# Four transformer layers with attention and routed expert networks

A Trainium2 kernel in Tile, and a series of changes to it. Each change is traced through the code, then its result is given.

The kernel runs four layers over sixteen blocks of 256 rows by 256 columns, whose rows stay in SBUF as `self.x`. `attention16` and `attention64` are software pipelines: every iteration has eight steps, and a plan string names the pieces of a step, each with the lag that says which block it works on. Side work is queued as closures in `self.sides`, `self.chores`, `self.fetches` and `self.puts`, and the loops pop these queues between the pieces. A `Routed` object scatters rows by indirect DMA into the DRAM tile `sent`; `experts` works through them 128 rows at a time, and the next attention fetches from `results` into `self.turns`. Semaphores follow from the traced reads and writes, so the order in which the closures are called decides what is written before it is read.

## The inputs

The reference program's inputs, by name, type and shape:

~~~text
x: float32 [16, 256, 256]
ctx_1024: float32 [16, 256, 256]
mask_BxS2_ik0: int32 [16, 256]
L0_xattn_Wq: float32 [256, 256]
L0_xattn_Wk: float32 [256, 256]
L0_xattn_Wv: float32 [256, 256]
L0_ffn_Wg: float32 [8, 256]
L0_ffn_ln_scale: float32 [8, 256]
L0_ffn_ln_bias: float32 [8, 256]
L0_ffn_W1: float32 [8, 256, 64]
L0_ffn_b1: float32 [8, 64]
L0_ffn_W2: float32 [8, 64, 256]
L0_ffn_b2: float32 [8, 256]
L1_xattn_w_q: float32 [256, 256]
L1_xattn_w_kv: float32 [256, 512]
L1_xattn_w_proj: float32 [256, 256]
L1_xattn_b_proj: float32 [256]
L1_xattn_g_x: float32 [256]
L1_xattn_b_x: float32 [256]
L1_xattn_g_kv: float32 [256]
L1_xattn_b_kv: float32 [256]
L1_ffn_Wg: float32 [256, 16]
L1_ffn_W1: float32 [16, 256, 1024]
L1_ffn_A1: float32 [16, 256, 16]
L1_ffn_B1: float32 [16, 16, 1024]
L1_ffn_W2: float32 [16, 1024, 256]
L1_ffn_A2: float32 [16, 1024, 16]
L1_ffn_B2: float32 [16, 16, 256]
L2_xattn_Wq: float32 [256, 256]
L2_xattn_bq: float32 [256]
L2_xattn_Wk: float32 [256, 256]
L2_xattn_bk: float32 [256]
L2_xattn_Wv: float32 [256, 256]
L2_xattn_bv: float32 [256]
L2_xattn_Wo: float32 [256, 256]
L2_xattn_bo: float32 [256]
L2_ffn_ln1_w: float32 [256]
L2_ffn_c_attn_w: float32 [256, 768]
L2_ffn_c_proj_w: float32 [256, 256]
L2_ffn_ln2_w: float32 [256]
L2_ffn_router_w: float32 [256, 8]
L2_ffn_w1: float32 [256, 4096]
L2_ffn_w2: float32 [4096, 256]
L3_xattn_g1: float32 [256]
L3_xattn_b1: float32 [256]
L3_xattn_g2: float32 [256]
L3_xattn_b2: float32 [256]
L3_xattn_Wq: float32 [256, 512]
L3_xattn_Wkv: float32 [256, 1024]
L3_xattn_Wout: float32 [512, 256]
L3_xattn_bout: float32 [256]
L3_ffn_weight: float32 [256, 256]
L3_ffn_bias: float32 [256]
~~~

## The kernel

This version passes the check below. Parts that the changes do not touch are left out, as marked.

~~~python
from contextlib import ExitStack, contextmanager
import ml_dtypes
import numpy as np
import concourse.bass as bass
import concourse.tile as tile
from concourse import bass_isa, mybir
F32 = mybir.dt.float32
BF16 = mybir.dt.bfloat16
BF = ml_dtypes.bfloat16
I32 = mybir.dt.int32
U32 = mybir.dt.uint32
AF = mybir.ActivationFunctionType
ALU = mybir.AluOpType
AX = mybir.AxisListType
ALL = {getattr(mybir.EngineType, e) for e in ("PE", "Activation", "DVE", "Pool", "SP")}
DATA = mybir.DependencyInfo(mybir.DependencyClass.Sync, mybir.DependencyReason.DATA)
P = 128
B = 16
S = 256
D = 256
NI = S // P
NC = D // P
NB = 8
BLK = 512
EPS = 1e-5
MASK_FILL = -1e9
CAUSAL_FILL = -1e30
FP8_MAX = 448.0
FAR = 2.0 ** 20
# ... lines 30 to 34 left out
FILL_ROW = 8
HN, HD = 8, 64
class Stack:
    def __init__(self, ctx, tc, aps):
        self.ctx, self.tc, self.nc, self.a = ctx, tc, tc.nc, aps
        pool = lambda name, bufs, **kw: ctx.enter_context(tc.tile_pool(name=name, bufs=bufs, **kw))
# ... lines 41 to 47 left out
        self.sides, self.ps_side = [], None
    def side(self, n=10**6, keep=0):
        for _ in range(min(n, len(self.sides) - keep)):
            self.sides.pop(0)()
    def side_sums(self):
        if self.ps_side is not None:
            return self.tile(self.ps_side, [P, 2, S], "side")
        pool, tag = self.ps_spare
        return self.tile(pool, [P, 2, NI, S], tag)[:, 0]
    def name(self, what):
        self.uid += 1
        return f"{what}_{self.uid}"
    @contextmanager
    def psum(self, big, out, one):
        with ExitStack() as ctx:
            pool = lambda name, bufs: ctx.enter_context(
                self.tc.tile_pool(name=self.name(name), bufs=bufs, space=bass.MemoryType.PSUM)
# ... lines 65 to 67 left out
    def tile(self, pool, shape, tag, dtype=F32):
        return pool.tile(shape, dtype, tag=tag, name=self.name(tag))
    def constants(self):
        nc = self.nc
        self.ident = self.tile(self.keep, [P, P], "ident")
        nc.scalar.dma_start(self.ident, self.a["c_ident"])
        self.ones = self.tile(self.keep, [1, P], "ones")
        nc.vector.memset(self.ones, 1.0)
        self.mhalf = self.tile(self.keep, [P, NI], "mhalf")
        nc.gpsimd.memset(self.mhalf, -0.5)
        self.ident_b = self.loaded("c_ident_b", [P, P], BF16)
        self.sel = self.loaded("c_sel_max", [P, 2, P], BF16)
        self.parts = self.loaded("c_parts", [P, 4, P], BF16)
        self.causal = self.loaded("c_causal", [P, 4, P], BF16)
        self.fill_ones = self.loaded("c_fill_ones", [P, P], BF16)
        self.odd = self.loaded("c_odd", [P, 1])
        self.fill_col = self.loaded("c_fill_col", [P, 1])
        self.sel_col = self.loaded("c_sel_col", [P, 2])
        self.vs = []
        for n in range(3):
            v = self.tile(self.keep, [P, NI, 16, 32], f"v{n}")
            nc.gpsimd.memset(v, 1.0)
            self.vs.append(v)
        self.negs = []
        for n in range(2):
            m = self.tile(self.keep, [P, NI, P], f"neg{n}", BF16)
            nc.vector.memset(m, 0.0)
            r = m.rearrange("p i (j r) -> p i j r", r=32)
            nc.vector.memset(r[:, :, :, FILL_ROW : FILL_ROW + 3], 1.0)
            self.negs.append(m)
        self.spot = self.tile(self.keep, [1, 1], "spot")
    def loaded(self, key, shape, dtype=F32):
        t = self.tile(self.keep, shape, key, dtype)
        self.nc.scalar.dma_start(t, self.a[key])
        return t
    def load_rows(self, first, behind):
        nc = self.nc
        for b in range(first, behind):
            t = self.tile(self.keep, [P, NI, D], f"x{b}")
            nc.sync.dma_start(t, self.a["x"][b].rearrange("(i p) d -> p i d", p=P))
            self.x.append(t)
    def context(self, pool, b):
        t = self.tile(pool, [P, NI, D], "ctx")
        self.nc.sync.dma_start(t, self.a["ctx_1024"][b].rearrange("(i p) d -> p i d", p=P))
        return t
    def column(self, pool, key, n):
        t = self.tile(pool, [P, n], key)
        self.nc.sync.dma_start(t, self.a[key])
        return t
    def row(self, pool, key, n=D):
        t = self.tile(pool, [1, n], key)
        self.nc.sync.dma_start(t, self.a[key])
        return t
    def row_all(self, pool, key, n=D):
        t = self.tile(pool, [P, n], key)
        self.nc.sync.dma_start(t, self.a[key].partition_broadcast(P))
        return t
    def matrix(self, pool, src, tag, n):
        t = self.tile(pool, [P, src.shape[0] // P, n], tag)
        self.nc.sync.dma_start(t, src.rearrange("(c p) n -> p c n", p=P))
        return t
    def mean_var(self, pool, src, tag):
        nc = self.nc
        st = self.tile(pool, [P, NI, nc.vector.BN_STATS_DIM], tag + "st")
        mv = self.tile(pool, [P, NI, nc.vector.BN_AGGR_DIM], tag + "mv")
        for i in range(NI):
            nc.vector.bn_stats(st[:, i, :], src[:, i, :])
        for i in range(NI):
            nc.vector.bn_aggr(mv[:, i, :], st[:, i, :])
        return mv
    def rstd(self, pool, mv, tag, twice=False):
        nc = self.nc
        t = self.tile(pool, [P, NI], tag + "ve")
        r = self.tile(pool, [P, NI], tag + "r")
        if twice:
            nc.gpsimd.tensor_scalar(t, mv[:, :, 1], 1.0 + EPS, EPS * EPS, ALU.mult, ALU.add)
        else:
            nc.gpsimd.tensor_scalar(t, mv[:, :, 1], EPS, None, ALU.add)
        nc.gpsimd.tensor_tensor(r, t, self.mhalf, ALU.pow)
        return r
    def centred(self, pool, src, mv, r, tag):
        t = self.tile(pool, [P, NI, D], tag)
        self.centre(t, src, mv, r)
        return t
    def centre(self, into, src, mv, r):
        for i in range(NI):
            self.nc.vector.tensor_scalar(
                into[:, i, :], src[:, i, :], mv[:, i, 0:1], r[:, i : i + 1], ALU.subtract, ALU.mult
            )
    def transposed(self, src, dst, scale=None, shift=None, ps=None):
        nc = self.nc
        if ps is None:
            ps = self.tile(self.ps_1, [P, NC, S], "ps1")
# ... lines 161 to 173 left out
    PLANS = {
# ... lines 175 to 215 left out
    def attention16(self, plan, *, after=None, **how):
        nc, tc = self.nc, self.tc
        self.how = how
        plan = [[(p[:-2], int(p[-2:])) for p in step.split()] for step in self.PLANS[plan]]
        with ExitStack() as ctx:
            pool = lambda name, bufs: ctx.enter_context(
                tc.tile_pool(name=self.name(name), bufs=bufs, reuse_waits="tile")
            )
            self.att1, self.att, self.att3 = pool("a1", 1), pool("a2", 2), pool("a3", 3)
            self.pTs, self.att6 = pool("a4", 4), pool("a6", 6)
            ctx.enter_context(self.psum(*how.get("banks", (2, 1, 3))))
            self.own, self.inner = how.get("own", False), how.get("inner", False)
            self.is_causal, self.masked = how.get("causal", False), how.get("masked", False)
            self.after, self.ahead, later = after, how.get("ahead"), how.get("later")
            with tc.manual_schedule(engines=ALL):
                work = [{"b": b} for b in range(B)]
                if not (self.own or self.ahead):
                    for b in range(2):
                        work[b]["ctx"] = self.context(self.att, b)
                if "rows" in how:
                    how["rows"]()
                self.ps_spare, self.v_free = (self.ps_big, "psb"), (2,)
                if self.ready:
                    self.ready.standing(self.att1)
                at = lambda b: work[b] if 0 <= b < B else None
                lags = [lag for step in plan for _, lag in step]
                for it in range(-max(lags), B - min(lags)):
                    if self.ready and self.ready.asked <= it + 4 < B:
                        self.fetches += self.ready.fetched(it + 4)
                    for s in range(8):
                        self.scores(at(it), at(it + 1), s)
                        self.side(1 if it < 0 else 10**6 if it < B - 1 else 0)
                        if later is not None and (it, s) == (B - 1, 1):
                            self.sides, self.v_free = later.pieces(), (1, 2)
                        if it >= B - 1 and self.sides:
                            self.side(1)
                        for piece, lag in plan[s]:
                            if piece == "chores":
                                for _ in range(min(3, len(self.chores)) if it >= 0 else 0):
                                    self.chores.pop(0)()
                            elif at(it + lag):
                                getattr(self, "do_" + piece.rstrip("0123"))(at(it + lag), *map(int, piece[len(piece.rstrip("0123")):]))
                        if at(it + 1) or at(it - 2):
                            for jobs in [self.fetches or self.puts] + ([self.puts] if s in (1, 3) else []):
                                if jobs:
                                    if at(it + 1):
                                        self.in_step(at(it + 1), s)
                                    jobs.pop(0)()
                    for go in self.fetches:
                        go()
                    self.fetches = []
                while self.puts:
                    self.puts.pop(0)()
        self.ready = None
    def in_step(self, wm, s):
        t, e, jj = s // 4, s // 2 % 2, s % 2
        self.nc.gpsimd.tensor_copy(self.spot, wm["max"][0:1, t, 0, 2 * (1 - jj), e, 0:1])
    def do_load(self, w):
        b, dma = w["b"], self.nc.sync.dma_start
        if self.ahead:
            w["k"] = self.tile(self.att3, [P, 2, S], "k")
            dma(w["k"], self.ahead.k[b])
            w["v"] = self.vs[b % 3]
            dma(w["v"], self.ahead.v[b])
            if self.masked:
                w["fill"] = self.tile(self.att3, [P, 2, S], "fill", BF16)
                dma(w["fill"], self.ahead.fill[b])
        elif not self.own and b > 1:
            w["ctx"] = self.context(self.att, b)
# ... lines 285 to 305 left out
    def do_turn_x(self, w):
        w["xT"] = self.tile(self.att1, [P, NC, S], "xT")
        self.transposed(w["xn"], w["xT"], self.how.get("q_scale"), self.how.get("q_shift"))
    def do_turn_c(self, w):
        w["cT"] = w["xT"]
        if not self.own:
            w["cT"] = self.tile(self.att1, [P, NC, S], "cT")
            self.transposed(w["ctx"], w["cT"])
    def do_q(self, w, t=None):
# ... lines 315 to 318 left out
        if t == 0:
            w["max"] = self.tile(self.att, [P, 2, NI, 4, 2, 3], "max")
# ... lines 321 to 323 left out
        q, qo = self.tile(self.att3, [P, 2, S], "q"), self.tile(self.att3, [P, 2, S], "qo")
# ... lines 325 to 334 left out
    def do_k(self, w, t):
# ... lines 336 to 339 left out
        k = w["k"] = self.tile(self.att3, [P, 2, S], "k")
# ... lines 341 to 344 left out
    def half(self, w, key, m, src, t):
        if t == 0:
            w[key] = self.tile(self.ps_1, [P, 2, S], "ps1")
# ... lines 348 to 352 left out
    def half_of_rows(self, w, key, src, m, i):
        if i == 0:
            w[key] = self.tile(self.ps_1, [P, NI, D], "ps1")
# ... lines 356 to 372 left out
    def scores(self, we, wm, s):
# ... lines 374 to 377 left out
        if we:
            pe = self.tile(self.ps_big, [P, 2, NI, S], "psb")
        if wm:
            pm = self.tile(self.ps_big, [P, 2, NI, S], "psb")
# ... lines 382 to 418 left out
        if we:
            pT = self.tile(self.pTs, [P, 2, NI, S], "pT")
# ... lines 421 to 451 left out
    def do_negT(self, w, t):
        nc = self.nc
        ps = self.tile(self.ps_1, [P, S], "ps1", BF16)
        for i in range(NI):
            nc.tensor.transpose(ps[:, i * P : (i + 1) * P], self.negs[t][:, i, :], self.ident_b)
        negT = self.tile(self.att3, [P, S], f"negT{t}", BF16)
        nc.scalar.copy(negT, ps)
        w.setdefault("negT", {})[t] = negT
    def do_pv(self, w, g):
        nc, causal = self.nc, self.is_causal
        t, e = divmod(g, 2)
        if e == 0:
            w["po", t] = self.tile(self.ps_o, [P, 2, S], "pso")
# ... lines 465 to 473 left out
        if e == 1:
            uT = self.tile(self.att1, [P, 2, S], "uT")
            nc.scalar.copy(uT, po)
            w["uT", t] = uT
    def do_quotients(self, w, t):
        nc = self.nc
        if t == 0:
            w["o"] = self.tile(self.att1, [P, NI, D], "o")
        ps = self.tile(self.ps_1, [P, NI, 2, P], "ps1")
# ... lines 483 to 486 left out
        inv = self.tile(self.small, [P, NI, 8], "inv")
# ... lines 488 to 490 left out
    def do_turn_o(self, w):
# ... lines 492 to 494 left out
        w["oT"] = self.tile(self.att1, [P, NC, S], "oT")
        self.transposed(w["o"], w["oT"])
    def do_inner(self, w):
        if self.inner:
            w["inner"] = self.centred(self.att, self.x[w["b"]], w["mv"], w["r"], "inner")
    def do_p(self, w, i=None):
# ... lines 501 to 506 left out
        if i == 1:
            rows = w.get("inner", self.x[w["b"]])
            self.nc.vector.tensor_tensor(rows, ps, rows, ALU.add)
    def weights16(self, name, out=True):
        keys = ("wq", "wk", "wv") + (("wo",) if out else ())
        return {k: self.matrix(self.aw, self.a[name + k], k, D) for k in keys}
    PLAN64 = (
        "turn_x+1 turned20-1 scores0+0 turned21-1 largest0+0 r-2 pv1-1 turned30-1",
        "results+2 exponentials0+0 fetch+0",
        "q0+1 load1+1 scores1+0 pv2-1 quotients0+0 largest1+0 exponentials1+0",
        "turned31-1 q1+1 fetch+0 results+2 x_stats+2 r-2",
        "turned00+0 scores2+0 quotients1+0 largest2+0 r-2",
        "scores3+0 exponentials2+0 fetch+0 largest3+0 pv3-1",
        "turned01+0 quotients2+0 p0-1 turned10+0 exponentials3+0 x_norm+2 load0+2 p1-1",
        "chores+0 quotients3+0 turned11+0 pv0+0 r-1 fetch+0",
    )
    def attention64(self, *, after, **how):
        nc, tc = self.nc, self.tc
        self.how, self.after = how, after
        plan = [[(p[:-2], int(p[-2:])) for p in step.split()] for step in self.PLAN64]
        with ExitStack() as ctx:
            pool = lambda name, bufs, **kw: ctx.enter_context(
                tc.tile_pool(name=self.name(name), bufs=bufs, reuse_waits="tile", **kw)
# ... lines 530 to 533 left out
            with tc.manual_schedule(engines=ALL):
                work = [{"b": b, "P": {}, "PT": {}, "oT": None} for b in range(B)]
                at = lambda b: work[b] if 0 <= b < B else None
                self.ps_spare, self.v_free = (self.ps_m, "psm"), (2,)
                self.ready.standing(self.att1)
                for it in range(-3, B + 3):
                    if self.ready.asked <= it + 3 < B:
                        self.fetches += self.ready.fetched(it + 3)
                    for s in range(8):
                        self.side(2 if it < 0 else 10**6)
                        for piece, lag in plan[s]:
                            name = piece.rstrip("0123")
                            if piece == "chores":
                                for _ in range(min(3, len(self.chores))):
                                    self.chores.pop(0)()
# ... lines 549 to 557 left out
    def load64(self, w, t):
        ahead, dma = self.how["ahead"], self.nc.sync.dma_start
        if t == 0:
            w["k"] = self.tile(self.att, [P, 4, S], "k")
# ... lines 562 to 574 left out
    def x_stats64(self, w):
        w["mv"] = self.mean_var(self.att, self.x[w["b"]], "x")
        w["xr"] = self.rstd(self.att, w["mv"], "x", True)
# ... lines 578 to 581 left out
    def turn_x64(self, w):
        w["xT"] = self.tile(self.att1, [P, NC, S], "xT")
        self.transposed(w["xn"], w["xT"], self.how["q_scale"], self.how["q_shift"])
    def half64(self, m, src, t):
        ps = self.tile(self.ps_1, [P, 2, S], "ps1")
# ... lines 587 to 593 left out
    def q64(self, w, t):
        if t == 0:
            w["q"] = self.tile(self.att, [P, 4, S], "q")
            w["sum"], w["neg"] = (self.tile(self.att, [P, 4, 2, NI], n) for n in ("sum", "neg"))
        self.nc.scalar.mul(w["q"][:, 2 * t : 2 * t + 2, :], self.half64(self.how["wq"], w["xT"], t), self.how["scale"])
    def scores64(self, w, t):
        q, k = w["q"], w["k"]
        pm = w["pm", t] = self.tile(self.ps_m, [P, 2, NI, S], "psm")
# ... lines 602 to 607 left out
    def largest64(self, w, t):
        self.nc.vector.tensor_reduce(w["neg"][:, t], w["pm", t], AX.X, ALU.max, negate=True)
    def exponentials64(self, w, t):
        p, pm = self.tile(self.pTs, [P, 2, NI, S], "P"), w.pop(("pm", t))
# ... lines 612 to 618 left out
    def quotients64(self, w, t):
        nc = self.nc
        inv = self.tile(self.small, [P, 2, NI], "inv")
# ... lines 622 to 624 left out
    def turned64(self, w, t, u):
        nc, p = self.nc, w["P"][t]
        if u == 0:
            w["PT"][t] = self.tile(self.att, [P, 2, NI, S], "PT")
        ps = self.tile(self.ps_t, [P, NI, S], "pst")
# ... lines 630 to 633 left out
    def pv64(self, w, t):
        nc = self.nc
        pT = w["PT"].pop(t)
        if t == 0:
            w["oT"] = self.tile(self.att, [P, 4, S], "oT")
        po = self.tile(self.ps_1, [P, S], "ps1")
# ... lines 640 to 646 left out
    def p64(self, w, i):
        nc, xs, wo = self.nc, self.x[w["b"]][:, i, :], self.how["wo"]
        ps = self.tile(self.ps_1, [P, D], "ps1")
# ... lines 650 to 652 left out
    def weights64(self, pool):
        return {k: self.tile(pool, [P, 4 if k == "wo" else NC, D if k == "wo" else HN * HD], k) for k in ("wq", "wk", "wv", "wo")}
# ... lines 655 to 658 left out
    def layer0(self):
        nc, tc, a = self.nc, self.tc, self.a
        with ExitStack() as ctx:
            own = ctx.enter_context(tc.tile_pool(name="l0", bufs=1))
# ... lines 663 to 665 left out
            def weights(one):
                t["w1"] = self.tile(one, [P, NC, 8, 64], "w1")
                for c in range(NC):
                    nc.sync.dma_start(t["w1"][:, c], a["L0_w1"][:, c * P : (c + 1) * P, :].rearrange("e p h -> p e h"))
                for key in ("ls", "lb"):
                    t[key] = self.tile(one, [P, NC, 8], key)
                    nc.sync.dma_start(t[key], a["L0_" + key].rearrange("(c p) e -> p c e", p=P))
                t["b1"] = self.tile(one, [64, 8], "b1")
                nc.sync.dma_start(t["b1"], a["L0_b1"])
                nc.sync.dma_start(r.w2[0:64], a["L0_w2"].rearrange("e h d -> h e d"))
                nc.sync.dma_start(r.w2[64:65], a["L0_b2"])
            def scaled(one):
                both = self.tile(one, [P, 8, NC * 64 + 1], "w1b")
                nc.vector.memset(both, 0.0)
                for c in range(NC):
                    nc.vector.tensor_tensor(
                        both[:, :, c * 64 : (c + 1) * 64], t["w1"][:, c], bcast(t["ls"][:, c], 2, 64), ALU.mult
                    )
                ps = self.tile(self.ps_1, [64, 8], "ps1")
                for e in range(8):
                    for c in range(NC):
                        nc.tensor.matmul(
                            ps[:, e : e + 1], t["w1"][:, c, e, :], t["lb"][:, c, e : e + 1],
                            start=c == 0, stop=c == NC - 1,
                        )
                nc.vector.tensor_tensor(both[0:64, :, NC * 64], ps, t["b1"], ALU.add)
                nc.sync.dma_start(r.w1.rearrange("(e p) n -> p e n", p=P), both)
            def after(b, rows):
                mv = self.mean_var(self.att, rows, "i")
                rs = self.rstd(self.att, mv, "i", True)
                yield
                xn = self.centred(self.att, rows, mv, rs, "rn")
                yield
                yield from r.route(self.att, b, xn)
            self.begin1()
            with tc.tile_pool(name="l0w", bufs=1) as one:
                load = lambda first: lambda: self.load_rows(first, min(first + 4, B))
                clear, *zeros = r.clear(one)
                self.chores += [load(4), r.constants, clear, r.begin, lambda: weights(one), load(8)]
                self.chores += [load(12), self.load1, *zeros]
                for n, fill in enumerate(self.ahead1.fills()):
                    self.chores.insert(8 + 2 * n, fill)
                self.chores.insert(10, lambda: scaled(one))
                self.attention16("L0", relu=True, scale=0.25, after=after, later=self.ahead1, rows=lambda: self.load_rows(1, 4), **w)
            self.next_weights = {k: self.matrix(self.aw, a["L1_" + k], k, D) for k in ("wq", "wo")}
            with self.low_rank1():
                r.experts(AF.Gelu, head=(14, 10), each=1, keep=10, sides=True)
    def begin1(self):
        self.held1 = ExitStack()
        self.right = lambda name, bufs, held=self.held1: held.enter_context(
            self.tc.tile_pool(name=name, bufs=bufs, side="right")
        )
        one, a = self.right("l1a", 1), self.a
        w = {k: self.tile(one, [P, NC, D], k) for k in ("wk", "wv")}
        scale, shift = self.tile(one, [P, 2], "gkv"), self.tile(one, [P, 2], "bkv")
        def load1():
            for k in ("wk", "wv"):
                self.nc.sync.dma_start(w[k], a["L1_" + k].rearrange("(c p) n -> p c n", p=P))
            self.nc.sync.dma_start(scale, a["L1_gkv"])
            self.nc.sync.dma_start(shift, a["L1_bkv"])
        self.load1 = load1
        self.ahead1 = Ahead(self, self.right, "L1", **w, norm=True, scale=scale, shift=shift, masked=True)
    @contextmanager
    def low_rank1(self):
# ... lines 730 to 732 left out
        with ExitStack() as held:
            lora = self.right("lora", 3, held)
            def load(e):
                def go():
                    nc.sync.dma_start(r.w2[:, e], a["L1_w2"][e].rearrange("(f p) d -> p f d", p=P))
                return go
            def low_rank(e, half):
                at = slice(half * 512, half * 512 + 512)
                t = {}
                def read():
                    for key, n, src in (
                        ("a1", D, a["L1_a1t"][e]), ("b1", 512, a["L1_b1"][e, :, at]),
                        ("a2", 512, a["L1_a2t"][e, :, at]), ("b2", D, a["L1_b2"][e]),
                    ):
                        t[key] = self.tile(lora, [16, n], key)
                        nc.sync.dma_start(t[key], src)
                    t["w1"] = self.tile(lora, [P, NC, 512], "w1")
                    nc.sync.dma_start(t["w1"], a["L1_w1"][e, :, at].rearrange("(c p) f -> p c f", p=P))
                def first():
                    for c in range(NC):
                        ps = self.side_sums().rearrange("p u n -> p (u n)")
                        nc.tensor.matmul(ps, t["a1"][:, c * P : (c + 1) * P], t["b1"], start=True, stop=True)
                        into = t["w1"][:, c, :]
                        nc.vector.tensor_tensor(into, ps, into, ALU.add)
                    row = (2 * e + half) * P
                    nc.sync.dma_start(r.w1[row : row + P, :], t["w1"].rearrange("p c f -> p (c f)"))
                def second():
                    for f in range(0, 4, 2):
                        ps = self.side_sums()
                        for u in range(2):
                            nc.tensor.matmul(
                                ps[:, u, :], t["a2"][:, (f + u) * P : (f + u + 1) * P], t["b2"], start=True, stop=True
                            )
                        into = r.w2[:, e, 4 * half + f : 4 * half + f + 2, :]
                        nc.vector.tensor_tensor(into, ps, into, ALU.add)
                return read, first, second
            r.constants()
            pieces, self.sides = self.sides, []
            pieces.insert(6, r.begin)
            sums = [low_rank(e, half) for e in range(4) for half in range(2)]
            self.sides += [sums[0][0], sums[1][0]]
            for n, (_, first, second) in enumerate(sums):
                if n % 2 == 0:
                    self.sides.append(load(n // 2))
                self.sides += [*pieces[:2], *(read for read, *_ in sums[n + 2 : n + 3]), first, second]
                del pieces[:2]
            self.sides += pieces
            yield
    def layer1(self):
        r, w = self.routed1, self.next_weights
        with self.held1:
            self.held2 = ExitStack()
            pool = lambda name, bufs: self.held2.enter_context(self.tc.tile_pool(name=name, bufs=bufs))
# ... lines 786 to 790 left out
            with self.tc.tile_pool(name="l1x", bufs=1) as own:
                col = lambda key: self.column(own, key, 2)
                def after(b, rows):
                    mv = self.mean_var(self.att, rows, "i")
                    rs = self.rstd(self.att, mv, "i")
                    yield
                    xn = self.centred(self.att, rows, mv, rs, "rn")
                    yield
                    yield from r.route(self.att, b, xn)
# ... lines 800 to 805 left out
    def layer2_attention(self):
        w = self.next_weights
        with self.held2, self.tc.tile_pool(name="l2a", bufs=1) as own:
# ... lines 809 to 812 left out
    def layer2_ffn(self, loads, w3):
        nc, tc, a = self.nc, self.tc, self.a
        with ExitStack() as ctx:
            own = ctx.enter_context(tc.tile_pool(name="l2", bufs=1))
# ... lines 817 to 821 left out
            )
            def load(e):
                def go():
                    at = slice(e * 512, e * 512 + 512)
                    nc.sync.dma_start(r.w2[:, e], a["L2f_w2"][at, :].rearrange("(f p) d -> p f d", p=P))
                return go
            self.chores += [r.constants, *(load(e) for e in range(3)), r.begin, *(load(e) for e in range(3, 8)), *loads]
            def after(b, rows):
                mv = self.mean_var(self.att, rows, "i")
                rs = self.rstd(self.att, mv, "i")
                yield
                xn = self.centred(self.att, rows, mv, rs, "rn")
                nc.gpsimd.tensor_tensor(self.x[b], self.x[b], rows, ALU.add)
                yield
                yield from r.route(self.att, b, xn)
            self.held3 = ExitStack()
            pool = lambda name, bufs: self.held3.enter_context(self.tc.tile_pool(name=name, bufs=bufs, side="right"))
            one = pool("l3x", 1)
            col = lambda key: self.column(one, key, 2)
            self.ahead3 = Ahead(
                self, pool, "L3", wk=w3["wk"], wv=w3["wv"], norm=True, scale=col("L3_g2"), shift=col("L3_b2"),
            )
            self.attention16(
                "L2f", own=True, causal=True, scale=0.25, q_twice=True, q_scale=ln1, inner=True, after=after,
                later=self.ahead3, **w
            )
            r.experts(AF.Gelu, head=(12, 7), each=1, keep=24, sides=True)
    def layer3_attention(self, w):
        nc, a = self.nc, self.a
        with self.held3, self.tc.tile_pool(name="l3", bufs=1) as own:
            col = lambda key: self.column(own, key, 2)
            def after(b, rows):
                mv = self.mean_var(self.att, rows, "i")
                rs = self.rstd(self.att, mv, "i")
                yield
                xn = self.centred(self.att, rows, mv, rs, "rn")
                yield
                xnT = self.xnT[:, b]
                self.transposed(xn, xnT)
                yield
                nc.vector.tensor_reduce(
                    self.x_maxes[:, b : b + 1], xnT, AX.XY, ALU.max, apply_absolute_value=True
                )
                yield
            self.attention64(
                after=after, scale=0.125, q_scale=col("L3_g1"), q_shift=col("L3_b1"),
                o_add=self.row_all(own, "L3_bo"), ahead=self.ahead3, **w,
            )
    def fp8_scale(self, pool, sums, amax, tag):
        nc = self.nc
        row = self.tile(sums, [P, 2, S], "ps1")[0:1, 0, 0:P]
        nc.tensor.transpose(row, amax, self.ident)
        s, inv = self.tile(pool, [1, 1], tag + "s"), self.tile(pool, [1, 1], tag + "inv")
# ... lines 875 to 880 left out
    def fp8_rounded(self, pool, src, s, s20, dst, n):
        nc = self.nc
        t, big = self.tile(pool, [P, NC, n], "t8"), self.tile(pool, [P, NC, n], "big8")
# ... lines 884 to 890 left out
    def layer3(self, out, w):
        nc, tc = self.nc, self.tc
        with ExitStack() as ctx:
            pool = lambda name, bufs: ctx.enter_context(tc.tile_pool(name=name, bufs=bufs, reuse_waits="tile"))
            one = pool("q1", 1)
            self.xnT, self.x_maxes = self.tile(one, [P, B, NC, S], "xnT"), self.tile(one, [P, B], "x_maxes")
            wt, bias = self.tile(one, [P, NC, D], "w"), self.tile(one, [3, D], "bias")
            nc.sync.dma_start(bias, self.a["L3_bias"].partition_broadcast(3))
            ones3 = self.tile(one, [3, P], "ones3", BF16)
            nc.vector.memset(ones3, 1.0)
            wq = self.tile(one, [P, NC, D], "wq8", BF16)
            def scaled(sums, values, tag):
                n = values.shape[-1]
                ps = self.tile(sums, [P, 2, S], "ps1")[:, 0, 0:n]
                nc.tensor.matmul(ps, self.ones, values, start=True, stop=True)
                all_ = self.tile(one, [P, n], tag + "all")
                nc.vector.tensor_copy(all_, ps)
                return all_
            scales = []
            def load():
                nc.sync.dma_start(wt, self.a["L3_w"].rearrange("(c p) n -> p c n", p=P))
            def rounded():
                w_max = self.tile(one, [P, 1], "w_max")
                nc.vector.tensor_reduce(w_max, wt, AX.XY, ALU.max, apply_absolute_value=True)
                s, inv = self.fp8_scale(one, self.ps_1, w_max, "w")
                both = self.tile(one, [1, 2], "wboth")
# ... lines 917 to 925 left out
            sums, ps_1 = (ctx.enter_context(tc.tile_pool(name=n, bufs=b, **space)) for n, b in (("pss", 2), ("psq", 4)))
            with tc.manual_schedule(engines=ALL):
                x_max = self.tile(one, [P, 1], "x_max")
# ... lines 929 to 931 left out
                three = self.tile(one, [1, 3], "three")
# ... lines 933 to 937 left out
                bias3 = self.tile(one, [3, D], "bias3", BF16)
                for n in range(3):
                    part = self.tile(one, [3, D], f"part{n}", BF16)
# ... lines 941 to 948 left out
                def first(b):
                    xq = self.tile(two, [P, NC, S], "xq8", BF16)
                    self.fp8_rounded(two, self.xnT[:, b], three[:, 0:1], three[:, 1:2], xq, S)
                    return xq
                xq = first(0)
                for b in range(B):
                    ps = self.tile(ps_1, [P, NI, D], "psq")
# ... lines 956 to 963 left out
                    o = self.tile(two, [P, NI, D], "o16", BF16)
# ... lines 965 to 967 left out
    def run(self, out):
        self.load_rows(0, 1)
        self.constants()
        self.sent = self.tile(self.dram, [8 * Routed.region, D], "sent")
        self.results = self.tile(self.dram, [Routed.most * P, D], "results")
# ... lines 973 to 975 left out
        with self.tc.tile_pool(name="l3w", bufs=1) as pool:
# ... lines 977 to 979 left out
class Ahead:
    def __init__(self, stack, pool, name, *, wk, wv, norm=False, scale=None, shift=None, k_add=None, v_add=None, masked=False):
# ... lines 982 to 987 left out
        dram = lambda shape, what, dtype=F32: [s.tile(s.dram, shape, f"{name}{what}{b}", dtype) for b in range(B)]
        self.k = dram([P, self.nk, S], "k")
        self.v = dram([P, NI, 16, 32] if self.nk == 2 else [P, NI, HN * HD], "v")
        if masked:
            self.fill = dram([P, 2, S], "fill", BF16)
    def pieces(self):
        work, calls = [{"b": b} for b in range(B)], []
        def go(*jobs):
            jobs = [(f, work[b], *more) for f, b, *more in jobs if 0 <= b < B]
            if jobs:
                calls.append(lambda: [f(w, *more) for f, w, *more in jobs])
        for b in range(-4, B):
            go((self.load, b + self.lead), (self.turn, b + 1))
            for h in range(self.nk // 2):
                go(*([(self.stats, b + 3)] if h == 0 else []), (self.keys, b, h))
            if self.nk == 2:
                go((self.norms, b + 2), (self.values, b))
            else:
                for i in range(NI):
                    go(*([(self.norms, b + 2)] if i == 0 else []), (self.values64, b, i))
        return calls
    def load(self, w):
        s = self.s
        w["ctx"] = s.context(self.four, w["b"])
        if self.masked:
            w["raw"] = self.mask(w["b"])
# ... lines 1014 to 1023 left out
    def mask(self, b):
        raw = self.s.tile(self.four, [P, S], "raw", I32)
        self.s.nc.sync.dma_start(raw, self.s.a["mask_BxS2_ik0"][b].partition_broadcast(P))
        return raw
    def gone(self, raw):
        gp, keep = self.s.nc.gpsimd, self.s.tile(self.four, [P, S], "keep")
# ... lines 1030 to 1032 left out
    def fills(self):
        s, raws, calls = self.s, {}, []
        for b in range(B):
            def load(b=b):
                raws[b] = self.mask(b)
            def make(b=b):
                keep, fill = self.gone(raws.pop(b)), s.tile(self.one, [P, 2, S], "fill", BF16)
                for e in range(2):
                    s.nc.gpsimd.tensor_scalar(
                        fill[:, e, :], keep, s.fill_col, s.sel_col[:, e : e + 1], ALU.mult, ALU.add
                    )
                s.nc.sync.dma_start(self.fill[b], fill)
            calls += [load, make]
        return [calls[0], *(lambda c=calls[n : n + 2]: [f() for f in reversed(c)] for n in range(1, 2 * B - 1, 2)), calls[-1]]
    def turn(self, w):
        w["cT"] = self.s.tile(self.two, [P, NC, S], "cT")
        self.s.transposed(w["ctx"], w["cT"], self.scale, self.shift, self.s.side_sums())
    def keys(self, w, h):
        s, nc = self.s, self.s.nc
        if h == 0:
            w["k"] = s.tile(self.two, [P, self.nk, S], "k")
# ... lines 1054 to 1095 left out
class Routed:
# ... lines 1097 to 1099 left out
    def __init__(self, stack, pool, *, e, k, run, hidden, gate, tag, scale=None, w1=None):
        self.s, self.nc = stack, stack.nc
        self.e, self.k, self.run, self.hidden, self.scale = e, k, run, hidden, scale
        s, nc = stack, self.nc
        self.by_choice = run == e
        self.slots = k if self.by_choice else run
        self.asked = 2 if self.by_choice else 1
        self.tiles = self.rows * k * run // e // P + (run - 1 if self.by_choice else 0)
        self.all_tiles = self.tiles if self.by_choice else self.rows * min(k, run) // P + run - 1
        tile = lambda shape, name, dtype=F32: s.tile(pool, shape, name, dtype)
        keep = lambda shape, name, dtype=F32: s.tile(s.keep, shape, name + tag, dtype)
# ... lines 1111 to 1114 left out
        self.w1 = s.tile(s.dram, [run * self.groups * P, cols], "rw1" + tag) if w1 is None else w1
# ... lines 1116 to 1120 left out
        self.c, self.todo = {}, [(self.wg, s.a[gate].rearrange("(c p) e -> p c e", p=P))]
        def load(key, shape, dtype=F32, part=None):
            t = self.c[key] = tile(shape, key, dtype)
            src = s.a[f"{key}_{tag}"] if f"{key}_{tag}" in s.a else s.a[key]
            self.todo.append((t, src if part is None else src[:, 0:part]))
# ... lines 1126 to 1141 left out
        self.bound = run * self.region - 1
    def constants(self):
        for t, src in self.todo:
            self.nc.sync.dma_start(t, src)
    def begin(self):
        self.nc.vector.tensor_copy(self.next, self.c["c_base"])
    def clear(self, pool):
        z = self.s.tile(pool, [P, 4, D], "zeros")
        into = self.s.results.rearrange("(p r) d -> p r d", p=P)
        def first():
            self.nc.gpsimd.memset(z, 0.0)
            for e in range(8):
                self.nc.sync.dma_start(self.sent[e * self.region : e * self.region + P, :], z[:, 0, :])
        def some(r):
            return lambda: [self.nc.sync.dma_start(into[:, r + n : r + n + 4, :], z) for n in (0, 4) if r + n < self.most]
        return [first, *(some(r) for r in range(0, self.most, 8))]
    def route(self, pool, b, xn):
        s, nc, e, k, run, slots, c = self.s, self.nc, self.e, self.k, self.run, self.slots, self.c
        tile = lambda shape, tag, dtype=F32: s.tile(pool, shape, tag, dtype)
        tt, ts, reduce = nc.vector.tensor_tensor, nc.vector.tensor_scalar, nc.vector.tensor_reduce
        xT = s.tile(s.att1, [P, NC, S], "rT")
        s.transposed(xn, xT, self.scale)
        yield
        lg = s.tile(s.ps_1, [P, NI, e], "ps1")
# ... lines 1166 to 1195 left out
        ps = s.tile(s.ps_1, [P, 3, run], "ps1")
# ... lines 1197 to 1216 left out
        def put(i, j):
            def go():
                nc.gpsimd.memset(s.spot, 0.0)
                go = nc.gpsimd.indirect_dma_start(
                    out=self.sent, out_offset=bass.IndirectOffsetOnAxis(ap=to[:, i, j : j + 1], axis=0),
                    in_=xn[:, i, :], in_offset=None, bounds_check=self.bound, oob_is_err=False,
                ).ins
                if self.scatters:
                    s.tc.declare_no_dep(go, group=self.group, reason="each row has a place of its own")
                s.tc.add_to_no_dep_group(self.group, go)
                self.scatters.append(go)
# ... lines 1228 to 1246 left out
    def ends(self, pool):
        s, nc, run, c = self.s, self.nc, self.run, self.c
        tile = lambda shape, tag, dtype=F32: s.tile(pool, shape, tag, dtype)
# ... lines 1250 to 1265 left out
    def table(self, pool, tag, done, shape, no, n, last, step):
        s, nc, run = self.s, self.nc, self.run
        tt, ts = nc.vector.tensor_tensor, nc.vector.tensor_scalar
        tile = lambda what, sh=shape: s.tile(pool, sh, tag + what)
# ... lines 1270 to 1285 left out
    def indices(self, pool, rows, n, end):
        s, nc, run, c = self.s, self.nc, self.run, self.c
        tile = lambda shape, tag, dtype=F32: s.tile(pool, shape, tag, dtype)
# ... lines 1289 to 1302 left out
        if self.by_choice:
            def of(x, tag):
                t, r = tile([P, nr * slots, run], "t"), tile([P, nr * slots], tag)
                tt(t, self.chosen.rearrange("p n k e -> p (n k) e"), bcast(x, 1, nr * slots), ALU.mult)
# ... lines 1307 to 1327 left out
    def experts(self, func, head=(0, 0), each=0, keep=0, sides=False):
# ... lines 1329 to 1338 left out
        with ExitStack() as ctx:
            pool = lambda name, bufs, **kw: ctx.enter_context(tc.tile_pool(name=s.name(name), bufs=bufs, **kw))
# ... lines 1341 to 1349 left out
            done = s.tile(one, [P, run], "done")
            nc.vector.tensor_scalar(done, end, self.c["c_p"], None, ALU.is_le)
            first, expert = self.table(one, "p", done, [P, 1], self.c["c_p"], n, last, step)
            both = s.tile(one, [P, 3], "both")
# ... lines 1354 to 1357 left out
            regs = s.tile(one, [1, 3, P], "regs", I32)
            pt = s.tile(ps1, [1, 3, P], "psx")
# ... lines 1360 to 1363 left out
            if self.small:
                for u in range(3):
                    hT = s.tile(one, [hidden + 1, P], f"hT{u}")
# ... lines 1367 to 1386 left out
            def load(start):
                x = s.tile(eight, [P, D], "ex")
                go = nc.sync.dma_start(x, self.sent[bass.ds(start, P), :]).ins
                for put in self.scatters:
                    tc.add_manual_dep(go, put.name, DATA, reason="rows of any scatter")
                return x
            def load_w1(at):
                ws = []
                for g in range(self.groups):
                    ws.append(s.tile(w1s, [P, self.w1.shape[-1]], "ew1"))
                    nc.sync.dma_start(ws[-1], self.w1[bass.ds(at + g * P, P), :])
                return ws
            def turned(x):
                pt = s.tile(ps1, [P, NC, P], "psx")
                for c in range(NC):
                    nc.tensor.transpose(pt[:, c, :], x[:, c * P : (c + 1) * P], s.ident)
                xT = s.tile(four, [P, NC, P], "exT")
# ... lines 1404 to 1408 left out
            def hiddens(t, ws, xT):
                if self.small:
                    w, hT = ws[0], hTs[t % 3]
                    ph = s.tile(ps, [hidden, P], "psh")
# ... lines 1413 to 1418 left out
                hT = s.tile(two, [P, self.nf, P], "ehT")
                for g, w in enumerate(ws):
                    ph = s.tile(ps, [P, 4, P], "psh")
# ... lines 1422 to 1429 left out
            def result(into, place, hT):
                py = s.tile(ps1, [P, D], "psy")
# ... lines 1432 to 1438 left out
                y = s.tile(four, [P, D], "ey")
# ... lines 1440 to 1453 left out
            for t in range(many):
# ... lines 1455 to 1462 left out
                if t == 1:
                    indices = self.indices(one, rows, n, end)
                    if not self.by_choice:
                        total = s.tile(one, [1, 1], "total", I32)
# ... lines 1467 to 1478 left out
            with tc.If(more > many):
                left = self.all_tiles - many
                no = s.tile(one, [1, left], "no")
                nc.sync.dma_start(no, a["c_tile_no"][:, many : many + left])
                done = s.tile(one, [1, left, run], "rdone")
                nc.vector.tensor_tensor(done, bcast(no, 2, run), bcast(end[0:1], 1, left), ALU.is_ge)
                first, expert = self.table(one, "r", done, [1, left], no, n, last, step)
                late = s.tile(one, [1, 3, left], "late", I32)
# ... lines 1487 to 1495 left out
    def standing(self, pool):
        self.turns = []
        for u in range(2):
            y = self.s.tile(pool, [P, NI, self.slots, D], f"fetched{u}")
            if not self.by_choice:
                self.nc.vector.memset(y, 0.0)
            self.turns.append(y)
        for b in range(self.asked):
            for go in self.fetched(b):
                go()
    def fetched(self, b):
        def fetch(i, j):
            return lambda: self.nc.gpsimd.indirect_dma_start(
                out=self.turns[b % 2][:, i, j, :], out_offset=None, in_=self.results,
                in_offset=bass.IndirectOffsetOnAxis(ap=self.index[:, NI * b + i, j : j + 1], axis=0),
                bounds_check=self.all_tiles * P - 1, oob_is_err=False,
            )
        return [fetch(i, j) for i in range(NI) for j in range(self.slots)]
# ... lines 1514 to 1524 left out
def split(w):
    w = w.reshape(*w.shape[:-1], 2, 2, 4, 16)
    return np.swapaxes(w, -3, -2).reshape(*w.shape[:-4], 256)
def columns(v):
    return np.ascontiguousarray(v.reshape(-1, P).T)
def laid_out(i):
# ... lines 1531 to 1547 left out
    parts = lambda m: np.tile(m.reshape(4, 32, P).swapaxes(0, 1), (4, 1, 1)).astype(BF)
# ... lines 1549 to 1570 left out
    a["L1_a1t"], a["L1_b1"] = i["L1_ffn_A1"][:4].transpose(0, 2, 1), i["L1_ffn_B1"][:4]
    a["L1_a2t"], a["L1_b2"] = i["L1_ffn_A2"][:4].transpose(0, 2, 1), i["L1_ffn_B2"][:4]
# ... lines 1573 to 1589 left out
def kernel(**inputs):
# ... lines 1591 to 1594 left out
    aps = {
        k[3:]: nc.dram_tensor(k, v.shape, mybir.dt.from_np(v.dtype), kind="ExternalInput").ap()
        for k, v in arrays.items()
    }
    out = nc.dram_tensor("out", (B, S, D), F32, kind="ExternalOutput").ap()
# ... lines 1600 to 1604 left out
~~~

## The check

Each version is built for the chip and then run in the instruction-level simulator with its race detector on. The run must end, and the outputs must be finite and agree with the reference within bounds. A version can fail by a data race (a PSUM bank conflict among them), a semaphore race, a deadlock, NaN or inf, wrong values, a read of memory that it has not written, or a refusal by the build. The simulator fills memory that was never written with NaN and refuses most reads of bytes that still belong to an earlier tile. Tile gives a tile its slot at its first write; tiles of one tag take their slots in the order in which the code first writes them, while other ready work may be reordered; a deadlock over slots is found when the kernel is built.

## Change 1, to the kernel above

~~~diff
--- before.py
+++ after.py
@@ -768,7 +768,6 @@
                 return read, first, second
             r.constants()
             pieces, self.sides = self.sides, []
-            pieces.insert(6, r.begin)
             sums = [low_rank(e, half) for e in range(4) for half in range(2)]
             self.sides += [sums[0][0], sums[1][0]]
             for n, (_, first, second) in enumerate(sums):
@@ -825,7 +824,7 @@
                     at = slice(e * 512, e * 512 + 512)
                     nc.sync.dma_start(r.w2[:, e], a["L2f_w2"][at, :].rearrange("(f p) d -> p f d", p=P))
                 return go
-            self.chores += [r.constants, *(load(e) for e in range(3)), r.begin, *(load(e) for e in range(3, 8)), *loads]
+            self.chores += [r.constants, *(load(e) for e in range(8)), *loads]
             def after(b, rows):
                 mv = self.mean_var(self.att, rows, "i")
                 rs = self.rstd(self.att, mv, "i")
~~~

The change drops the two `r.begin` calls, from the `pieces` list in `low_rank1` and from the chores of `layer2_ffn`, and queues all eight `load(e)` calls there in a row. Two things are to be checked: whether `self.next` of each of those `Routed` objects is written before anything reads it, and whether the shortened `self.sides` and `self.chores` still run every piece before its consumer.

`begin` consists of `self.nc.vector.tensor_copy(self.next, self.c["c_base"])`. The kernel queues it three times, each time on another `Routed` object: in layer 0's chores, by `pieces.insert(6, r.begin)` for layer 1, and between the `load(e)` calls of `layer2_ffn`. Only the call on layer 0's object is left. `constants` issues the DMAs of `self.todo`, which fill `self.wg` and the entries of `self.c`; `c_base` arrives in a tile of its own and, for the other two objects, is now copied nowhere. When `after` in `layer1` reaches `yield from r.route(self.att, b, xn)` for block 0, `self.next` of that object has had no write.

The lists themselves keep their order. The pieces behind index 6 move up one place, and the eight `load(e)` calls write separate slices `r.w2[:, e]`.

So layer 1's `route` reads an unwritten tile and stops there. The L2f object has the same fault, but its attention comes after layer 1's. On a chip the starting places would be whatever bytes SBUF held.

Verdict: it reads memory that it has not written, or goes out of bounds.

Result: the version read memory that it had not written, or went out of bounds.

~~~text
RuntimeError: Attempt to read data for sbuf tensor next_1399_5927 (id: 847) accessed memory that's uninitialized
~~~

## Change 2, to the kernel above

This one passes the check and is taken as given; a later change starts from it.

~~~diff
--- before.py
+++ after.py
@@ -240,11 +240,11 @@
                 at = lambda b: work[b] if 0 <= b < B else None
                 lags = [lag for step in plan for _, lag in step]
                 for it in range(-max(lags), B - min(lags)):
-                    if self.ready and self.ready.asked <= it + 4 < B:
+                    if self.ready and 0 <= it + 4 < B:
                         self.fetches += self.ready.fetched(it + 4)
                     for s in range(8):
                         self.scores(at(it), at(it + 1), s)
-                        self.side(1 if it < 0 else 10**6 if it < B - 1 else 0)
+                        self.side(2 if it < 0 else 10**6 if it < B - 1 else 0)
                         if later is not None and (it, s) == (B - 1, 1):
                             self.sides, self.v_free = later.pieces(), (1, 2)
                         if it >= B - 1 and self.sides:
@@ -258,8 +258,6 @@
                         if at(it + 1) or at(it - 2):
                             for jobs in [self.fetches or self.puts] + ([self.puts] if s in (1, 3) else []):
                                 if jobs:
-                                    if at(it + 1):
-                                        self.in_step(at(it + 1), s)
                                     jobs.pop(0)()
                     for go in self.fetches:
                         go()
@@ -267,9 +265,6 @@
                 while self.puts:
                     self.puts.pop(0)()
         self.ready = None
-    def in_step(self, wm, s):
-        t, e, jj = s // 4, s // 2 % 2, s % 2
-        self.nc.gpsimd.tensor_copy(self.spot, wm["max"][0:1, t, 0, 2 * (1 - jj), e, 0:1])
     def do_load(self, w):
         b, dma = w["b"], self.nc.sync.dma_start
         if self.ahead:
@@ -511,14 +506,14 @@
         keys = ("wq", "wk", "wv") + (("wo",) if out else ())
         return {k: self.matrix(self.aw, self.a[name + k], k, D) for k in keys}
     PLAN64 = (
-        "turn_x+1 turned20-1 scores0+0 turned21-1 largest0+0 r-2 pv1-1 turned30-1",
-        "results+2 exponentials0+0 fetch+0",
-        "q0+1 load1+1 scores1+0 pv2-1 quotients0+0 largest1+0 exponentials1+0",
-        "turned31-1 q1+1 fetch+0 results+2 x_stats+2 r-2",
-        "turned00+0 scores2+0 quotients1+0 largest2+0 r-2",
-        "scores3+0 exponentials2+0 fetch+0 largest3+0 pv3-1",
-        "turned01+0 quotients2+0 p0-1 turned10+0 exponentials3+0 x_norm+2 load0+2 p1-1",
-        "chores+0 quotients3+0 turned11+0 pv0+0 r-1 fetch+0",
+        "quotients3-1 turn_x+1 turned20-1 scores0+0 turned21-1 largest0+0 results+2 r-2",
+        "exponentials0+0 fetch+0 q0+1 pv2-1",
+        "quotients0+0 turned30-1 scores1+0 largest1+0 exponentials1+0 turned31-1",
+        "fetch+0 r-2 results+2 q1+1",
+        "turned00+0 x_stats+2 scores2+0 turned01+0 quotients1+0 largest2+0 scores3+0 load1+1 r-2 pv3-1",
+        "pv0+0 exponentials2+0 largest3+0 quotients2+0 fetch+0",
+        "p0-1 turned10+0 p1-1 turned11+0 exponentials3+0",
+        "x_norm+2 load0+2 pv1+0 chores+0 r-1 fetch+0",
     )
     def attention64(self, *, after, **how):
         nc, tc = self.nc, self.tc
@@ -537,7 +532,7 @@
                 self.ps_spare, self.v_free = (self.ps_m, "psm"), (2,)
                 self.ready.standing(self.att1)
                 for it in range(-3, B + 3):
-                    if self.ready.asked <= it + 3 < B:
+                    if 0 <= it + 3 < B:
                         self.fetches += self.ready.fetched(it + 3)
                     for s in range(8):
                         self.side(2 if it < 0 else 10**6)
@@ -767,8 +762,7 @@
                         nc.vector.tensor_tensor(into, ps, into, ALU.add)
                 return read, first, second
             r.constants()
-            pieces, self.sides = self.sides, []
-            pieces.insert(6, r.begin)
+            pieces, self.sides = [r.begin, *self.sides], []
             sums = [low_rank(e, half) for e in range(4) for half in range(2)]
             self.sides += [sums[0][0], sums[1][0]]
             for n, (_, first, second) in enumerate(sums):
@@ -834,6 +828,9 @@
                 nc.gpsimd.tensor_tensor(self.x[b], self.x[b], rows, ALU.add)
                 yield
                 yield from r.route(self.att, b, xn)
+            self.attention16(
+                "L2f", own=True, causal=True, scale=0.25, q_twice=True, q_scale=ln1, inner=True, after=after, **w
+            )
             self.held3 = ExitStack()
             pool = lambda name, bufs: self.held3.enter_context(self.tc.tile_pool(name=name, bufs=bufs, side="right"))
             one = pool("l3x", 1)
@@ -841,10 +838,7 @@
             self.ahead3 = Ahead(
                 self, pool, "L3", wk=w3["wk"], wv=w3["wv"], norm=True, scale=col("L3_g2"), shift=col("L3_b2"),
             )
-            self.attention16(
-                "L2f", own=True, causal=True, scale=0.25, q_twice=True, q_scale=ln1, inner=True, after=after,
-                later=self.ahead3, **w
-            )
+            self.sides += self.ahead3.pieces()
             r.experts(AF.Gelu, head=(12, 7), each=1, keep=24, sides=True)
     def layer3_attention(self, w):
         nc, a = self.nc, self.a
@@ -1103,7 +1097,6 @@
         s, nc = stack, self.nc
         self.by_choice = run == e
         self.slots = k if self.by_choice else run
-        self.asked = 2 if self.by_choice else 1
         self.tiles = self.rows * k * run // e // P + (run - 1 if self.by_choice else 0)
         self.all_tiles = self.tiles if self.by_choice else self.rows * min(k, run) // P + run - 1
         tile = lambda shape, name, dtype=F32: s.tile(pool, shape, name, dtype)
@@ -1500,9 +1493,8 @@
             if not self.by_choice:
                 self.nc.vector.memset(y, 0.0)
             self.turns.append(y)
-        for b in range(self.asked):
-            for go in self.fetched(b):
-                go()
+        for go in self.fetched(0):
+            go()
     def fetched(self, b):
         def fetch(i, j):
             return lambda: self.nc.gpsimd.indirect_dma_start(
~~~

## Change 3, on top of change 2

~~~diff
--- before.py
+++ after.py
@@ -240,11 +240,11 @@
                 at = lambda b: work[b] if 0 <= b < B else None
                 lags = [lag for step in plan for _, lag in step]
                 for it in range(-max(lags), B - min(lags)):
-                    if self.ready and 0 <= it + 4 < B:
+                    if self.ready and self.ready.asked <= it + 4 < B:
                         self.fetches += self.ready.fetched(it + 4)
                     for s in range(8):
                         self.scores(at(it), at(it + 1), s)
-                        self.side(2 if it < 0 else 10**6 if it < B - 1 else 0)
+                        self.side(1 if it < 0 else 10**6 if it < B - 1 else 0)
                         if later is not None and (it, s) == (B - 1, 1):
                             self.sides, self.v_free = later.pieces(), (1, 2)
                         if it >= B - 1 and self.sides:
@@ -532,7 +532,7 @@
                 self.ps_spare, self.v_free = (self.ps_m, "psm"), (2,)
                 self.ready.standing(self.att1)
                 for it in range(-3, B + 3):
-                    if 0 <= it + 3 < B:
+                    if self.ready.asked <= it + 3 < B:
                         self.fetches += self.ready.fetched(it + 3)
                     for s in range(8):
                         self.side(2 if it < 0 else 10**6)
@@ -762,7 +762,8 @@
                         nc.vector.tensor_tensor(into, ps, into, ALU.add)
                 return read, first, second
             r.constants()
-            pieces, self.sides = [r.begin, *self.sides], []
+            pieces, self.sides = self.sides, []
+            pieces.insert(6, r.begin)
             sums = [low_rank(e, half) for e in range(4) for half in range(2)]
             self.sides += [sums[0][0], sums[1][0]]
             for n, (_, first, second) in enumerate(sums):
@@ -1097,6 +1098,7 @@
         s, nc = stack, self.nc
         self.by_choice = run == e
         self.slots = k if self.by_choice else run
+        self.asked = 2 if self.by_choice else 1
         self.tiles = self.rows * k * run // e // P + (run - 1 if self.by_choice else 0)
         self.all_tiles = self.tiles if self.by_choice else self.rows * min(k, run) // P + run - 1
         tile = lambda shape, name, dtype=F32: s.tile(pool, shape, name, dtype)
@@ -1493,8 +1495,9 @@
             if not self.by_choice:
                 self.nc.vector.memset(y, 0.0)
             self.turns.append(y)
-        for go in self.fetched(0):
-            go()
+        for b in range(self.asked):
+            for go in self.fetched(b):
+                go()
     def fetched(self, b):
         def fetch(i, j):
             return lambda: self.nc.gpsimd.indirect_dma_start(
~~~

The change restores `asked`, its fetch ranges and standing fetches, one side piece per early step, and `r.begin` at index 6, keeping the new `PLAN64` and the later `ahead3.pieces()`. Two things are to be checked: whether each block lands in `self.turns[b % 2]` between its predecessor's last read and its own `results`, and whether `ahead3.k` and `ahead3.v` are written before `load64` reads them.

`standing` fetches blocks 0 to `self.asked` - 1, and `attention64` then queues `fetched(it + 3)` from block `asked` on. Block b is thus queued at the head of iteration b-3, and `results+2` takes it in steps 0 and 3 of iteration b-2. The earlier tenant of `self.turns[b % 2]`, block b-2, had its `results+2` in iteration b-4. Within iteration `it` the fetches write turn (it + 3) % 2 while the results use turn (it + 2) % 2. With `asked` 2, block 2 is queued at -1 and block 0 was used at -2. The first `results+2` now stands in step 0 instead of step 1; the last `fetch+0` before it is step 7's in both plans. In `attention16`, `for go in self.fetches:` empties the queue every iteration. Each block lands between the two uses.

`ahead3.pieces()` needs at most 14 calls through b = 0 and 19 through b = 1. `self.side(2 if it < 0 else 10**6)` has had room for 32 when `load0+2` takes block 0 in step 7 of iteration -2, for 48 at block 1, and for everything at iteration 0, before block 2. All reads of `ahead3.k` and `ahead3.v` follow their writes.

Verdict: it passes the check.

Result: the version passed the check.

## Change 4, to the kernel above

This one passes the check and is taken as given; later changes start from it.

~~~diff
--- before.py
+++ after.py
@@ -740,31 +740,33 @@
                 at = slice(half * 512, half * 512 + 512)
                 t = {}
                 def read():
-                    for key, n, src in (
-                        ("a1", D, a["L1_a1t"][e]), ("b1", 512, a["L1_b1"][e, :, at]),
-                        ("a2", 512, a["L1_a2t"][e, :, at]), ("b2", D, a["L1_b2"][e]),
-                    ):
-                        t[key] = self.tile(lora, [16, n], key)
-                        nc.sync.dma_start(t[key], src)
+                    low = t["low"] = self.tile(lora, [2 * 32, 1152], "low")
+                    nc.sync.dma_start(low, a["L1_low"][2 * e + half])
                     t["w1"] = self.tile(lora, [P, NC, 512], "w1")
                     nc.sync.dma_start(t["w1"], a["L1_w1"][e, :, at].rearrange("(c p) f -> p c f", p=P))
                 def first():
+                    ps = [self.side_sums() for _ in range(NC)]
                     for c in range(NC):
-                        ps = self.side_sums().rearrange("p u n -> p (u n)")
-                        nc.tensor.matmul(ps, t["a1"][:, c * P : (c + 1) * P], t["b1"], start=True, stop=True)
+                        of = t["low"][32 * c : 32 * c + 16]
+                        nc.tensor.matmul(
+                            ps[c].rearrange("p u n -> p (u n)"), of[:, 0:P], of[:, P : P + 512], start=True, stop=True
+                        )
+                    for c in range(NC):
                         into = t["w1"][:, c, :]
-                        nc.vector.tensor_tensor(into, ps, into, ALU.add)
+                        nc.vector.tensor_tensor(into, ps[c].rearrange("p u n -> p (u n)"), into, ALU.add)
                     row = (2 * e + half) * P
                     nc.sync.dma_start(r.w1[row : row + P, :], t["w1"].rearrange("p c f -> p (c f)"))
                 def second():
-                    for f in range(0, 4, 2):
-                        ps = self.side_sums()
+                    ps = [self.side_sums() for _ in range(2)]
+                    for f in range(2):
                         for u in range(2):
+                            of = t["low"][32 * u : 32 * u + 16]
                             nc.tensor.matmul(
-                                ps[:, u, :], t["a2"][:, (f + u) * P : (f + u + 1) * P], t["b2"], start=True, stop=True
+                                ps[u][:, f, :], of[:, 640 + f * P : 640 + f * P + P], of[:, 896:1152], start=True, stop=True
                             )
-                        into = r.w2[:, e, 4 * half + f : 4 * half + f + 2, :]
-                        nc.vector.tensor_tensor(into, ps, into, ALU.add)
+                    for u in range(2):
+                        into = r.w2[:, e, 4 * half + 2 * u : 4 * half + 2 * u + 2, :]
+                        nc.vector.tensor_tensor(into, ps[u], into, ALU.add)
                 return read, first, second
             r.constants()
             pieces, self.sides = self.sides, []
@@ -1568,8 +1570,15 @@
     for k in ("g_x", "b_x", "g_kv", "b_kv"):
         a["L1_" + k.replace("_", "")] = columns(i["L1_xattn_" + k])
     a["L1_wg"], a["L1_w1"], a["L1_w2"] = i["L1_ffn_Wg"], i["L1_ffn_W1"][:4], i["L1_ffn_W2"][:4]
-    a["L1_a1t"], a["L1_b1"] = i["L1_ffn_A1"][:4].transpose(0, 2, 1), i["L1_ffn_B1"][:4]
-    a["L1_a2t"], a["L1_b2"] = i["L1_ffn_A2"][:4].transpose(0, 2, 1), i["L1_ffn_B2"][:4]
+    low = np.zeros((4, 2, 2, 32, 1152), np.float32)
+    for h in range(2):
+        for n in range(2):
+            at = slice(512 * h + 256 * n, 512 * h + 256 * n + 256)
+            low[:, h, n, 0:16, 0:128] = i["L1_ffn_A1"][:4, P * n : P * n + P, :].transpose(0, 2, 1)
+            low[:, h, n, 0:16, 128:640] = i["L1_ffn_B1"][:4, :, 512 * h : 512 * h + 512]
+            low[:, h, n, 0:16, 640:896] = i["L1_ffn_A2"][:4, at, :].transpose(0, 2, 1)
+            low[:, h, n, 0:16, 896:] = i["L1_ffn_B2"][:4]
+    a["L1_low"] = low.reshape(8, 64, 1152)
     a["L2_wq"], a["L2_wk"] = split(i["L2_xattn_Wq"]), split(i["L2_xattn_Wk"])
     a["L2_wv"], a["L2_wo"] = i["L2_xattn_Wv"], i["L2_xattn_Wo"]
     a["L2_bq"], a["L2_bk"] = columns(split(i["L2_xattn_bq"])), columns(split(i["L2_xattn_bk"]))
~~~

## Change 5, on top of change 4

~~~diff
--- before.py
+++ after.py
@@ -770,7 +770,6 @@
                 return read, first, second
             r.constants()
             pieces, self.sides = self.sides, []
-            pieces.insert(6, r.begin)
             sums = [low_rank(e, half) for e in range(4) for half in range(2)]
             self.sides += [sums[0][0], sums[1][0]]
             for n, (_, first, second) in enumerate(sums):
@@ -827,7 +826,7 @@
                     at = slice(e * 512, e * 512 + 512)
                     nc.sync.dma_start(r.w2[:, e], a["L2f_w2"][at, :].rearrange("(f p) d -> p f d", p=P))
                 return go
-            self.chores += [r.constants, *(load(e) for e in range(3)), r.begin, *(load(e) for e in range(3, 8)), *loads]
+            self.chores += [r.constants, *(load(e) for e in range(8)), *loads]
             def after(b, rows):
                 mv = self.mean_var(self.att, rows, "i")
                 rs = self.rstd(self.att, mv, "i")
~~~

The change removes `r.begin` from the `pieces` list in `low_rank1` and from the chores of `layer2_ffn`, where the eight `load(e)` calls become consecutive. Two things are to be checked: whether the pieces and chores, those behind the removed entries now one place earlier, keep their order against their consumers, and whether `self.next` holds `c_base` in both `Routed` objects when `route` first uses it.

In `low_rank1` every pass over `sums` appends `*pieces[:2]`, the `read` of `sums[n + 2]` where there is one, then `first` and `second`, and `load(n // 2)` stands ahead of both `second` calls of an expert. Taking one element out of `pieces` moves later key and value pieces up one place among themselves; no `read` changes sides with its `first`, and no `load` with its `second`. In `layer2_ffn`, `r.constants` still leads, and the eight loads fill distinct slices `r.w2[:, e]`. Both queues keep their order.

`self.next` gets `c_base` through `begin`, a `tensor_copy` on the Vector engine. The two removed entries were the calls for layer 1's and L2f's objects; the remaining `r.begin`, in `layer0`, belongs to layer 0's. `constants` loads the tables of `self.todo`, `c_base` among them, but not `self.next`. The `after` of `layer1` calls `r.route` for block 0, and `route` uses a `self.next` that nothing has written.

The read of uninitialised memory comes there. L2f's object lacks its copy too, but is reached a layer later. On a chip the rows would be placed by leftover bytes.

Verdict: it reads memory that it has not written, or goes out of bounds.

Result: the version read memory that it had not written, or went out of bounds.

~~~text
RuntimeError: Attempt to read data for sbuf tensor next_1399_5927 (id: 847) accessed memory that's uninitialized
~~~
